# A change to a kernel

A Trainium2 kernel in Tile. Each change is traced through the code before it is run; then its result is given, and at the end why.

## The inputs

From the reference program:

~~~python
kernel_name = 'mk_adaln_d2_jaxref_r4_a226e6'
~~~

The reference program's inputs, by name, type and shape:

~~~text
L0_attn_x: float32 [8, 1024, 256]
L0_attn_W_query: float32 [256, 256]
L0_attn_W_key: float32 [256, 256]
L0_attn_W_value: float32 [256, 256]
L0_attn_W_proj: float32 [256, 256]
L0_attn_b_proj: float32 [256]
L0_ffn_W_r: float32 [256, 256]
L0_ffn_W_k: float32 [256, 256]
L0_ffn_W_v: float32 [256, 256]
L0_ffn_mu_r: float32 [256]
L0_ffn_mu_k: float32 [256]
L0_c: float32 [8, 256]
L0_wmod: float32 [256, 1536]
L1_attn_Wq: float32 [256, 256]
L1_attn_Wk: float32 [256, 256]
L1_attn_Wv: float32 [256, 256]
L1_attn_Wo: float32 [256, 256]
L1_ffn_W: float32 [256, 256]
L1_ffn_b: float32 [256]
L1_ffn_lora_down: float32 [4, 100]
L1_ffn_lora_up: float32 [50, 4]
L1_ffn_down_aux: float32 [100, 256]
L1_ffn_up_aux: float32 [256, 50]
L1_c: float32 [8, 256]
L1_wmod: float32 [256, 1536]
~~~

## The kernel

This version passes the check below.

~~~python
from contextlib import ExitStack
import numpy as np
import concourse.bass as bass
import concourse.tile as tile
from concourse import mybir
from concourse._compat import with_exitstack
from concourse.masks import make_identity
F32 = mybir.dt.float32
F32R = mybir.dt.float32r
BF16 = mybir.dt.bfloat16
AF = mybir.ActivationFunctionType
ALU = mybir.AluOpType
B, T, D, H, DH = 8, 1024, 256, 16, 16
P = 128
NB = T // P
NBIG = -3.0e38
VW = 17
PRIO = 0
HACT = False
HB, YB, PTB, LAG, PAB, SMB = 4, 6, 3, 1, 3, 4
@with_exitstack
def kernel_body(
    ctx: ExitStack,
    tc: tile.TileContext,
    x_in,
    wq0, wk0, wv0, wp0, bp0,
    wr0, wkf0, wvf0, mur0, muk0,
    ct0, wmod0,
    wq1, wk1, wv1, wo1,
    wf1, bf1, ldT, luT, daux, uauxT,
    ct1, wmod1,
    rows, ones, rope,
    out,
    units=None,
):
    nc = tc.nc
    PE, ACT, DVE, POOL, SP = nc.tensor, nc.scalar, nc.vector, nc.gpsimd, nc.sync
    cp = ctx.enter_context(tc.tile_pool(name="cp", bufs=1))
    wp = ctx.enter_context(tc.tile_pool(name="wp", bufs=2))
    sp = ctx.enter_context(tc.tile_pool(name="sp", bufs=2))
    ps = ctx.enter_context(tc.tile_pool(name="ps", bufs=1, space=bass.MemoryType.PSUM))
    dp = ctx.enter_context(tc.tile_pool(name="dp", bufs=1, space=bass.MemoryType.DRAM))
    def pa(name):
        return ps.tile([P, 512], F32, tag="pa", name=name, bufs=PAB)
    def small(name):
        return sp.tile([P, D], F32, tag="small", name=name, bufs=2)
    ident = cp.tile([P, P], F32, tag="ident", name="ident")
    make_identity(nc, ident)
    mask = cp.tile([P, T], BF16, tag="mask", name="mask")
    POOL.memset(mask, 0.0)
    POOL.affine_select(mask[:, T - P :], mask[:, T - P :], [[-1, P]], ALU.is_ge, NBIG,
                       base=0, channel_multiplier=1)
    pw = cp.tile([P, 4], F32, tag="pw", name="pw")
    POOL.memset(pw, -0.5)
    NROW, MROW = 52, 52
    scr = {(l, i, n): dp.tile([4, 2, NROW, 2, T], F32R, tag=f"scr{n}{l}{i}", name=f"scr{n}{l}{i}")
           for l in range(2) for i in range(2) for n in "qk"}
    def init_rows(l, i):
        for n in "qk":
            POOL.dma_start(scr[l, i, n][:, :, 0:4], rows[l, "qk".index(n)])
    qt = [cp.tile([P, 2, T], F32R, tag=f"qt{i}", name=f"qt{i}") for i in range(3)]
    kt = [cp.tile([P, 2, T], F32R, tag=f"kt{i}", name=f"kt{i}") for i in range(2)]
    kz = [cp.tile([P, 2, T], F32R, tag=f"kz{i}", name=f"kz{i}") for i in range(2)]
    vt = [cp.tile([P, NB, 288], F32, tag=f"vt{i}", name=f"vt{i}") for i in range(2)]
    def init_q(i):
        for e in range(2):
            DVE.memset(qt[i][64 * e + 32 : 64 * e + 64].bitcast(F32), 0.0)
    def init_k(i):
        POOL.memset(kz[i].bitcast(F32), 0.0)
        POOL.dma_start(kt[i][MROW::64], ones)
    def init_v(i):
        POOL.memset(vt[i], 0.0)
        DVE.memset(vt[i][:, :, 0 : H * VW].rearrange("p j (h w) -> p j h w", w=VW)[:, :, :, 16:17], 1.0)
    x1 = [dp.tile([T, D], F32, tag=f"x1_{b}", name=f"x1_{b}") for b in range(B)]
    modT, gates, silu = {}, {}, {}
    def mod_start(l, ct):
        c = cp.tile([P, 2, B], F32, tag=f"mod_c{l}", name=f"mod_c{l}")
        SP.dma_start(c, ct.rearrange("(k p) b -> p k b", p=P))
        e = cp.tile([P, 2, B], F32, tag=f"mod_e{l}", name=f"mod_e{l}")
        ACT.activation(e, c, AF.Exp, scale=-1.0)
        DVE.tensor_scalar(e, e, 1.0, None, ALU.add)
        DVE.reciprocal(e, e)
        DVE.tensor_tensor(c, c, e, ALU.mult)
        silu[l] = c
        modT[l] = cp.tile([P, 4, 2, B], F32, tag=f"modT{l}", name=f"modT{l}")
        gates[l] = dp.tile([B, 2, D], F32, tag=f"gates{l}", name=f"gates{l}")
    def mod_part(l, wmod, ch):
        s, m = silu[l], modT[l]
        w = sp.tile([P, 2, D], F32, tag="wst", name=f"wmod{l}_{ch}")
        SP.dma_start(w, wmod.rearrange("(k p) n -> p k n", p=P)[:, :, ch * D : (ch + 1) * D])
        p = pa(f"pmod{l}_{ch}")
        fslot = {0: 0, 1: 1, 3: 2, 4: 3}
        if ch in fslot:
            for f in range(2):
                for k in range(2):
                    PE.matmul(p[:, f * B : (f + 1) * B], w[:, k, f * P : (f + 1) * P], s[:, k, :],
                              start=(k == 0), stop=(k == 1))
            DVE.tensor_scalar(m[:, fslot[ch], :, :], p[:, 0 : 2 * B].rearrange("p (f b) -> p f b", f=2),
                              1.0 if ch in (1, 4) else 0.0, None, ALU.add)
        else:
            for k in range(2):
                PE.matmul(p[:B, :D], s[:, k, :], w[:, k, :], start=(k == 0), stop=(k == 1))
            g = small(f"gate{l}_{ch}")[:B]
            DVE.tensor_copy(g, p[:B, :D])
            a = small(f"gabs{l}_{ch}")[:B]
            DVE.scalar_tensor_tensor(a, g, -1.0, g, ALU.mult, ALU.max)
            DVE.tensor_scalar(a, a, 0.25, None, ALU.max)
            DVE.tensor_scalar(g, g, 0.0, 2.0, ALU.is_ge, ALU.mult)
            DVE.scalar_tensor_tensor(g, g, 1.0, a, ALU.subtract, ALU.mult)
            SP.dma_start(gates[l][:, 0 if ch == 2 else 1, :], g)
    mu = cp.tile([P, 2, 2], F32, tag="mu", name="mu")
    SP.dma_start(mu[:, 0, :], mur0.rearrange("(k p) -> p k", p=P))
    SP.dma_start(mu[:, 1, :], muk0.rearrange("(k p) -> p k", p=P))
    def split(dst, src):
        DVE.tensor_copy(dst[:, 0], src)
        POOL.tensor_tensor(dst[:, 1], src, dst[:, 0].bitcast(F32), ALU.subtract)
    def weight(w, tag, name):
        raw = sp.tile([P, 2, D], F32, tag="wst", name=f"raw_{name}")
        SP.dma_start(raw, w.rearrange("(k p) n -> p k n", p=P))
        hl = wp.tile([P, 2, 2, D], F32R, tag=tag, name=f"w_{name}", bufs=1)
        split(hl, raw)
        return hl
    def gated(raw_src, g_bc, tag, name, scale=None):
        raw = sp.tile([P, 2, D], F32, tag="wst", name=f"rawg_{name}")
        SP.dma_start(raw, raw_src.rearrange("(k p) n -> p k n", p=P))
        wg = sp.tile([P, 2, D], F32, tag="wst", name=f"wg_{name}")
        gb = g_bc.unsqueeze(1).broadcast_to((P, 2, D))
        if scale is None:
            POOL.tensor_tensor(wg, raw, gb, ALU.mult)
        else:
            DVE.scalar_tensor_tensor(wg, raw, scale, gb, ALU.mult, ALU.mult)
        hl = wp.tile([P, 2, 2, D], F32R, tag=tag, name=f"wgs_{name}", bufs=1)
        split(hl, wg)
        return hl
    W = {}
    TERMS = ((0, 0), (0, 1), (1, 0))
    def layer_weights(l):
        if l == 0:
            W["q"], W["k"], W["v"] = (weight(w, t, f"{t}0") for w, t in ((wq0, "wq"), (wk0, "wk"), (wv0, "wv")))
        else:
            W["q"], W["k"], W["v"] = (weight(w, t, f"{t}1") for w, t in ((wq1, "wq"), (wk1, "wk"), (wv1, "wv")))
    def ffn_weights():
        W["r"], W["kf"] = weight(wr0, "wr", "r0"), weight(wkf0, "wkf", "kf0")
    wtot = dp.tile([D, D], F32, tag="wtot", name="wtot")
    def lora_weight():
        ld = small("ld")
        SP.dma_start(ld[:100, 0:4], ldT)
        da = small("da")
        SP.dma_start(da[:100, :], daux)
        p1 = pa("p_l1")
        PE.matmul(p1[:4, :D], ld[:100, 0:4], da[:100, :], start=True, stop=True)
        t1 = small("t1")
        DVE.tensor_copy(t1[:4, :], p1[:4, :D])
        lu = small("lu")
        SP.dma_start(lu[:4, 0:50], luT)
        p2 = pa("p_l2")
        PE.matmul(p2[:50, :D], lu[:4, 0:50], t1[:4, :], start=True, stop=True)
        t2 = small("t2")
        DVE.tensor_copy(t2[:50, :], p2[:50, :D])
        ua = small("ua")
        SP.dma_start(ua[:50, :], uauxT)
        wt = sp.tile([P, 2, D], F32, tag="wst", name="wt")
        SP.dma_start(wt, wf1.rearrange("(k p) n -> p k n", p=P))
        p3 = pa("p_l3")
        for k in range(2):
            PE.matmul(p3[:, k * D : (k + 1) * D], t2[:50, k * P : (k + 1) * P], ua[:50, :], start=True, stop=True)
        DVE.tensor_tensor(wt, wt, p3.rearrange("p (k n) -> p k n", k=2), ALU.add)
        SP.dma_start(wtot.rearrange("(k p) n -> p k n", p=P), wt)
    bias_bc = {}
    def bias_load(l, src):
        t = cp.tile([P, D], F32, tag=f"bias{l}", name=f"bias{l}")
        SP.dma_start(t, src.partition_broadcast(P))
        bias_bc[l] = t
    def layernorm_T(l, which, b, xt, name, ys):
        st = sp.tile([P, 4, 6], F32, tag="st", name=f"st_{name}")
        mv = sp.tile([P, 4, 2], F32, tag="mv", name=f"mv_{name}")
        for j in range(4):
            DVE.bn_stats(st[:, j, :], xt[:, j, :])
            DVE.bn_aggr(mv[:, j, :], st[:, j, :])
        yield
        rs = sp.tile([P, 4], F32, tag="rs", name=f"rs_{name}")
        DVE.tensor_scalar(rs, mv[:, :, 1], 1e-5, None, ALU.add)
        POOL.tensor_tensor(rs, rs, pw, ALU.pow)
        nb = sp.tile([P, 4], F32, tag="nb", name=f"nb_{name}")
        DVE.scalar_tensor_tensor(nb, mv[:, :, 0], -1.0, rs, ALU.mult, ALU.mult)
        xn = sp.tile([P, 4, D], F32, tag="xn", name=f"xn_{name}", bufs=1)
        for j in range(4):
            ACT.activation(xn[:, j, :], xt[:, j, :], AF.Identity, scale=rs[:, j : j + 1], bias=nb[:, j : j + 1])
        yield
        for k in range(2):
            pt = pa(f"ptr_{name}_{k}")
            for j in range(4):
                PE.transpose(pt[:, j * P : (j + 1) * P], xn[:, j, k * P : (k + 1) * P], ident)
            ACT.activation(ys[k], pt, AF.Identity,
                           scale=modT[l][:, 2 * which + 1, k, b : b + 1],
                           bias=modT[l][:, 2 * which, k, b : b + 1])
            yield
    def split_T(ys, name):
        hl = []
        for k in range(2):
            h = sp.tile([P, 512], F32R, tag="h2", name=f"h_{name}_{k}", bufs=HB)
            if HACT:
                ACT.copy(h, ys[k])
            else:
                DVE.tensor_copy(h, ys[k])
            lo = sp.tile([P, 512], F32R, tag="l2", name=f"l_{name}_{k}", bufs=HB)
            POOL.tensor_tensor(lo, ys[k], h.bitcast(F32), ALU.subtract)
            hl.append((h, lo))
        return hl
    def ytile(name):
        return sp.tile([P, 512], F32, tag="y2", name=name, bufs=YB)
    def proj_T(p, w, hl, m):
        with tc.high_priority(offset=PRIO):
            proj_T_(p, w, hl, m)
    def proj_T_(p, w, hl, m):
        n = 0
        for k in range(2):
            for wi, xi in TERMS:
                PE.matmul(p, w[:, wi, k, m * P : (m + 1) * P], hl[k][xi], start=(n == 0), stop=(n == 5))
                n += 1
    def proj_tok(p, w, hl, j):
        with tc.high_priority(offset=PRIO):
            proj_tok_(p, w, hl, j)
    def proj_tok_(p, w, hl, j):
        n = 0
        for k in range(2):
            for wi, xi in TERMS:
                PE.matmul(p, hl[k][xi][:, j * P : (j + 1) * P], w[:, wi, k, :], start=(n == 0), stop=(n == 5))
                n += 1
    def src_x(l, b):
        return x_in[b] if l == 0 else x1[b]
    def load_x(l, b, c, name):
        xt = sp.tile([P, 4, D], F32, tag="x", name=name, bufs=3)
        SP.dma_start(xt, src_x(l, b)[c * 512 : (c + 1) * 512, :].rearrange("(j p) d -> p j d", p=P))
        return xt
    def pre(u):
        l, b = divmod(u, B)
        if b == 0 and u != first:
            layer_weights(l)
            yield
        V = vt[u % 2]
        for c in range(2):
            tok = slice(c * 512, (c + 1) * 512)
            xt = load_x(l, b, c, f"xa_{u}_{c}")
            ys = [ytile(f"ya_{u}_{c}_{k}") for k in range(2)]
            yield from layernorm_T(l, 0, b, xt, f"a_{u}_{c}", ys)
            hl = split_T(ys, f"a_{u}_{c}")
            yield
            if l == 1:
                cs = sp.tile([P, 2, 512], F32, tag="sc", name=f"cs_{u}_{c}", bufs=1)
                SP.dma_start(cs, rope[:, :, tok].rearrange("s p t -> p s t"))
            for m in range(2):
                for n in ("q", "k"):
                    p = pa(f"p{n}_{u}_{c}_{m}")
                    proj_T(p, W[n], hl, m)
                    h = sp.tile([P, 512], F32R, tag="h2", name=f"{n}h_{u}_{c}_{m}", bufs=HB)
                    lo = sp.tile([P, 512], F32R, tag="l2", name=f"{n}l_{u}_{c}_{m}", bufs=HB)
                    if l == 0:
                        raw = ytile(f"raw{n}_{u}_{c}_{m}")
                        ACT.copy(raw, p)
                        DVE.tensor_copy(h, raw)
                        POOL.tensor_tensor(lo, raw, h.bitcast(F32), ALU.subtract)
                    else:
                        sw = ytile(f"sw{n}_{u}_{c}_{m}")
                        DVE.stream_shuffle(sw, p, SWAP)
                        t1 = ytile(f"rt{n}_{u}_{c}_{m}")
                        DVE.tensor_tensor(t1, p, cs[:, 0, :], ALU.mult)
                        POOL.tensor_tensor(sw, sw, cs[:, 1, :], ALU.mult)
                        POOL.tensor_tensor(t1, t1, sw, ALU.add)
                        ACT.copy(h, t1)
                        POOL.tensor_tensor(lo, t1, h.bitcast(F32), ALU.subtract)
                    dst = scr[l, u % 2, n].rearrange("g e r m t -> (g e) r m t")
                    for t, part in enumerate((h, lo, h) if n == "q" else (h, h, lo)):
                        SP.dma_start(dst[:, 4 + 16 * t : 20 + 16 * t, m, tok].bitcast(F32), part.bitcast(F32))
                    yield
            for jj in range(2):
                p = pa(f"pv_{u}_{c}_{jj}")
                for j2 in range(2):
                    proj_tok(p[:, j2 * D : (j2 + 1) * D], W["v"], hl, 2 * jj + j2)
                j0 = 4 * c + 2 * jj
                ACT.copy(
                    V[:, j0 : j0 + 2, 0 : H * VW].rearrange("p j (h w) -> p j h w", w=VW)[:, :, :, 0:DH],
                    p.rearrange("p (j h w) -> p j h w", j=2, w=DH),
                )
                yield
    QK = {}
    def aug(u, g):
        n = len(QK)
        Q, K = QK[u, g] = qt[n % 3], kt[n % 2]
        for e in range(2):
            SP.dma_start(Q[64 * e : 64 * e + NROW].bitcast(F32), scr[u // B, u % 2, "q"][g, e].bitcast(F32))
        return Q, K
    def rowmax(u, g):
        Q, K = aug(u, g)
        src = scr[u // B, u % 2, "k"]
        mx = sp.tile([P, 2, 2, 2, NB], F32, tag="mx", name=f"mx_{u}_{g}")
        for p in range(2):
            Z = kz[p]
            for e in range(2):
                SP.dma_start(Z[64 * e : 64 * e + NROW, e].bitcast(F32), src[g, e, :, p].bitcast(F32))
            if p == 1:
                for e in range(2):
                    SP.dma_start(K[64 * e : 64 * e + NROW].bitcast(F32), src[g, e].bitcast(F32))
            yield
            for i in range(NB):
                n = P * (i + 1)
                nh = 2 if n > 512 else 1
                w = n // nh
                for hf in range(nh):
                    sm = [ps.tile([P, 512], F32, tag="sm", name=f"sm_{u}_{g}_{p}_{i}_{e}_{hf}", bufs=SMB) for e in range(2)]
                    for e in range(2):
                        PE.matmul(sm[e][:, :w], Q[:, p, i * P : (i + 1) * P], Z[:, e, hf * w : (hf + 1) * w],
                                  start=True, stop=True)
                    for e in range(2):
                        dump = sp.tile([P, 512], BF16, tag="dump", name=f"dump_{u}_{g}_{p}_{i}_{e}_{hf}")
                        m0 = T - n + hf * w
                        DVE.tensor_tensor_reduce(dump[:, :w], sm[e][:, :w], mask[:, m0 : m0 + w], -1.0, 3.0e38,
                                                 ALU.add, ALU.min, mx[:, hf, e, p, i : i + 1])
                yield
        for e in range(2):
            DVE.tensor_tensor(mx[:, 0, e, :, 4:NB], mx[:, 0, e, :, 4:NB], mx[:, 1, e, :, 4:NB], ALU.min)
        pt = pa(f"pmx_{u}_{g}")
        PE.transpose(pt[:32, :P], mx[:, 0].rearrange("q e p i -> q (e p i)"), ident)
        mt = sp.tile([32, P], F32R, tag="mt", name=f"mt_{u}_{g}")
        DVE.tensor_copy(mt, pt[:32, :P])
        SP.dma_start(Q[MROW::64].rearrange("e p (i f) -> e (p i) f", f=P).bitcast(F32), mt.bitcast(F32))
    CTX, ANCHOR = {}, [None]
    def attend(u, g):
        kr = NROW + 1
        Q, K = QK[u, g]
        V = vt[u % 2]
        if g == 0:
            CTX[u] = dp.tile([2, 4, P, 512], F32, tag="ctx", name=f"ctx_{u}", bufs=2)
        pend = []
        def flush(pv, c, j, off, pt):
            for i4 in (3, 2, 1, 0):
                h = 8 * (i4 % 2) + 2 * g + i4 // 2
                PE.matmul(pv[32 * i4 : 32 * i4 + 32, off:512], V[:, j, VW * h : VW * h + 32],
                          pt[:, i4, 0 : 512 - off], start=(j == 0), stop=(j == 4 * c + 3))
            if j == 4 * c + 3:
                cu = sp.tile([P, 512], F32, tag="cu", name=f"cu_{u}_{g}_{c}", bufs=2)
                ACT.copy(cu, pv)
                SP.dma_start(CTX[u][c, g], cu)
        for c in range(2):
            pv = ps.tile([P, 512], F32, tag="pv", name=f"pvo_{u}_{g}_{c}", bufs=1)
            for j in range(4 * c + 4):
                off = max(0, P * j - 512 * c)
                w = 512 - off
                pt = sp.tile([P, 4, 512], F32, tag="pt", name=f"pt_{u}_{g}_{c}_{j}", bufs=PTB)
                n = 2 if w <= 256 else 1
                for p0 in range(0, 2, n):
                    st = [pa(f"st_{u}_{g}_{c}_{j}_{p0}_{e}") for e in range(2)]
                    for p in range(p0, p0 + n):
                        for e in range(2):
                            ANCHOR[0] = PE.matmul(
                                      st[e][:, (p - p0) * w : (p - p0 + 1) * w],
                                      K[64 * e : 64 * e + kr, p, j * P : (j + 1) * P],
                                      Q[64 * e : 64 * e + kr, p, 512 * c + off : 512 * c + 512], start=True, stop=True)
                    for e in range(2):
                        ACT.activation(pt[:, 2 * e + p0 : 2 * e + p0 + n, :w],
                                       st[e][:, : n * w].rearrange("k (p q) -> k p q", p=n), AF.Exp, scale=0.25)
                if P * j >= 512 * c:
                    POOL.affine_select(pt[:, :, 0:P], pt[:, :, 0:P], [[0, 4], [1, P]], ALU.is_ge, 0.0,
                                       base=0, channel_multiplier=-1)
                pend.append((pv, c, j, off, pt))
                if len(pend) > LAG:
                    flush(*pend.pop(0))
                yield
        for args in pend:
            flush(*args)
    CARRY = {}
    def post(u, halves=False):
        l, b = divmod(u, B)
        rdr = dp.tile([32, 512], F32, tag="rdr", name=f"rdr_{u}", bufs=2)
        def reciprocals(c0, c1):
            n = 64 * (c1 - c0)
            rec = sp.tile([P, P], F32, tag="rec", name=f"rec_{u}_{c0}")[:n]
            SP.dma_start(rec, CTX[u][c0:c1].rearrange("c g (i r) (a f) -> (c g i) r a f", r=32, f=P)[:, 16])
            DVE.reciprocal(rec, rec)
            SP.dma_start(rdr[16 * c0 : 16 * c1].rearrange("h (a f) -> (h a) f", f=P), rec)
        if not halves:
            reciprocals(0, 2)
        g_bc = sp.tile([P, 2, D], F32, tag="gbc", name=f"gbc_{u}", bufs=1)
        SP.dma_start(g_bc, gates[l][b].partition_broadcast(P))
        if l == 0:
            wo = gated(wp0, g_bc[:, 0], "wo", f"p_{u}")
            wf = gated(wvf0, g_bc[:, 1], "wf", f"v_{u}", scale=0.5)
        else:
            wo = gated(wo1, g_bc[:, 0], "wo", f"o_{u}")
            wf = gated(wtot, g_bc[:, 1], "wf", f"f_{u}")
        bb = sp.tile([P, D], F32, tag="bb", name=f"bb_{u}", bufs=1)
        POOL.tensor_tensor(bb, bias_bc[l], g_bc[:, l], ALU.mult)
        yield
        carry = None
        for c in range(2):
            if halves:
                reciprocals(c, c + 1)
            ctx_n = []
            for p in range(2):
                cx = ytile(f"cx_{u}_{c}_{p}")
                SP.dma_start(cx, CTX[u][c].rearrange("g (e p r) t -> p (g e) r t", p=2, r=32)[p, :, 0:DH])
                rb = ytile(f"rb_{u}_{c}_{p}")
                SP.dma_start(rb, rdr.rearrange("(c g e p) t -> c p (g e) t", c=2, g=4, e=2)[c, p]
                             .rearrange("h (o t) -> h o t", o=1).broadcast_to((8, DH, 512)))
                POOL.tensor_tensor(rb, cx, rb, ALU.mult)
                ctx_n.append(rb)
            yield
            hl = split_T(ctx_n, f"c_{u}_{c}")
            yield
            xt = load_x(l, b, c, f"xb_{u}_{c}")
            POOL.tensor_tensor(xt, xt, bb.unsqueeze(1).broadcast_to((P, 4, D)), ALU.add) if l == 0 else None
            for jj in range(2):
                p = pa(f"po_{u}_{c}_{jj}")
                for j2 in range(2):
                    proj_tok(p[:, j2 * D : (j2 + 1) * D], wo, hl, 2 * jj + j2)
                xs = xt[:, 2 * jj : 2 * jj + 2, :].rearrange("p j d -> p (j d)")
                DVE.tensor_tensor(xs, xs, p, ALU.add)
                yield
            ys = [ytile(f"yf_{u}_{c}_{k}") for k in range(2)]
            yield from layernorm_T(l, 1, b, xt, f"f_{u}_{c}", ys)
            if l == 0:
                new = sp.tile([P, 2, 1], F32, tag="carry", name=f"carry_{u}_{c}")
                for k in range(2):
                    ACT.copy(new[:, k, :], ys[k][:, 511:512])
                ds_ = []
                for k in range(2):
                    d = ytile(f"d_{u}_{c}_{k}")
                    DVE.tensor_tensor(d[:, 1:512], ys[k][:, 1:512], ys[k][:, 0:511], ALU.subtract)
                    if c == 0:
                        DVE.tensor_copy(d[:, 0:1], ys[k][:, 0:1])
                    else:
                        DVE.tensor_tensor(d[:, 0:1], ys[k][:, 0:1], carry[:, k, :], ALU.subtract)
                    ds_.append(d)
                carry = new
                yield
                mixed = []
                for s_ in range(2):
                    mixed.append([])
                    for k in range(2):
                        h = sp.tile([P, 512], F32R, tag="h2", name=f"mh_{u}_{c}_{s_}_{k}", bufs=HB)
                        lo = sp.tile([P, 512], F32R, tag="l2", name=f"ml_{u}_{c}_{s_}_{k}", bufs=HB)
                        t = ds_[k] if s_ == 1 else ytile(f"mx_{u}_{c}_{k}")
                        DVE.scalar_tensor_tensor(t, ds_[k], mum1[:, s_, k : k + 1], ys[k], ALU.mult, ALU.add)
                        DVE.tensor_copy(h, t)
                        POOL.tensor_tensor(lo, t, h.bitcast(F32), ALU.subtract)
                        mixed[s_].append((h, lo))
                    yield
                    if s_ == 0:
                        sig = sp.tile([P, 4, D], F32, tag="sc", name=f"sig_{u}_{c}", bufs=1)
                        for jj in range(2):
                            p = pa(f"pr_{u}_{c}_{jj}")
                            for j2 in range(2):
                                proj_tok(p[:, j2 * D : (j2 + 1) * D], W["r"], mixed[0], 2 * jj + j2)
                            ACT.activation(sig[:, 2 * jj : 2 * jj + 2, :], p.rearrange("p (j d) -> p j d", j=2),
                                           AF.Tanh, scale=0.5)
                            yield
                kas = []
                for m in range(2):
                    p = pa(f"pk_{u}_{c}_{m}")
                    proj_T(p, W["kf"], mixed[1], m)
                    kr_ = ytile(f"kr_{u}_{c}_{m}")
                    ACT.activation(kr_, p, AF.Relu)
                    POOL.tensor_tensor(kr_, kr_, kr_, ALU.mult)
                    kas.append(kr_)
                    yield
                hl = split_T(kas, f"k_{u}_{c}")
                yield
                for jj in range(2):
                    p = pa(f"pf_{u}_{c}_{jj}")
                    for j2 in range(2):
                        proj_tok(p[:, j2 * D : (j2 + 1) * D], wf, hl, 2 * jj + j2)
                    xs = xt[:, 2 * jj : 2 * jj + 2, :].rearrange("p j d -> p (j d)")
                    ss = sig[:, 2 * jj : 2 * jj + 2, :].rearrange("p j d -> p (j d)")
                    DVE.scalar_tensor_tensor(ss, ss, 1.0, p, ALU.add, ALU.mult)
                    POOL.tensor_tensor(xs, xs, ss, ALU.add)
                    yield
                SP.dma_start(x1[b][c * 512 : (c + 1) * 512, :].rearrange("(j p) d -> p j d", p=P), xt)
            else:
                hl = split_T(ys, f"f_{u}_{c}")
                POOL.tensor_tensor(xt, xt, bb.unsqueeze(1).broadcast_to((P, 4, D)), ALU.add)
                yield
                for jj in range(2):
                    p = pa(f"pf_{u}_{c}_{jj}")
                    for j2 in range(2):
                        proj_tok(p[:, j2 * D : (j2 + 1) * D], wf, hl, 2 * jj + j2)
                    xs = xt[:, 2 * jj : 2 * jj + 2, :].rearrange("p j d -> p (j d)")
                    DVE.tensor_tensor(xs, xs, p, ALU.add)
                    yield
                SP.dma_start(out[b, c * 512 : (c + 1) * 512, :].rearrange("(j p) d -> p j d", p=P), xt)
    SWAP = [(i // 16) * 16 + (i % 16 + 8) % 16 for i in range(32)]
    seq = list(range(2 * B)) if units is None else units
    first = seq[0]
    mum1 = cp.tile([P, 2, 2], F32, tag="mum1", name="mum1")
    def run(gen):
        n = 0
        for _ in gen:
            n += 1
        return n
    def chain(*gens):
        for g_ in gens:
            if g_ is not None:
                yield from g_
    def setup():
        init_v(1)
        for ch in (2, 3, 4, 5):
            mod_part(0, wmod0, ch)
            yield
        DVE.tensor_scalar(mum1, mu, -1.0, None, ALU.add)
        bias_load(0, bp0)
        bias_load(1, bf1)
        ffn_weights()
        yield
        init_rows(0, 1)
        for i in range(2):
            init_rows(1, i)
        mod_start(1, ct1)
        for ch in range(6):
            mod_part(1, wmod1, ch)
            yield
        lora_weight()
        yield
    init_v(0)
    init_q(0)
    for i in range(2):
        init_k(i)
    mod_start(0, ct0)
    layer_weights(0)
    for ch in (1, 0):
        mod_part(0, wmod0, ch)
    init_rows(0, 0)
    run(pre(first))
    run(rowmax(first, 0))
    init_q(1)
    init_q(2)
    LEAD = 16
    PINM, PINS = False, True
    POST0, POST1, PRE0, PRE1 = 22, 52, 2, 22
    NPIECE = {("pre", 0): 22, ("pre", 1): 22, ("post", 0): 37, ("post", 1): 23}
    class Stream:
        def __init__(self, gen, t0, t1, n, pin):
            self.pin = pin
            self.gen, self.t0, self.t1, self.n, self.done, self.live = gen, t0, t1, n, 0, True
        def advance(self, t):
            if self.pin and ANCHOR[0] is not None:
                with tc.issue_after(ANCHOR[0].ins):
                    self.emit(t)
            else:
                self.emit(t)
        def emit(self, t):
            want = (t + 1 - self.t0) * self.n / (self.t1 - self.t0) if t + 1 < self.t1 else 10**9
            while self.live and self.done < want:
                if next(self.gen, 0) is None:
                    self.done += 1
                else:
                    self.live = False
    def mstream(u, g):
        yield from rowmax(u, g)
    streams = [Stream(setup(), 0, 24, 12, False)]
    for s, u in enumerate(seq):
        for g in range(4):
            t = 48 * s + 12 * g - LEAD
            if s or g:
                streams.append(Stream(mstream(u, g), t, t + 12, 18, PINM))
        if s > 0:
            streams.append(Stream(post(seq[s - 1]), 48 * s + POST0, 48 * s + POST1, NPIECE["post", seq[s - 1] // B], PINS))
        if s + 1 < len(seq):
            streams.append(Stream(pre(seq[s + 1]), 48 * s + PRE0, 48 * s + PRE1, NPIECE["pre", seq[s + 1] // B], PINS))
    streams.sort(key=lambda x: x.t0)
    for st in streams:
        if st.t0 < 0:
            st.t0, st.t1 = 0, max(st.t1, 4)
    t = 0
    for u in seq:
        for g in range(4):
            for _ in attend(u, g):
                for st in streams:
                    if st.live and st.t0 <= t:
                        st.advance(t)
                t += 1
    for st in streams:
        run(st.gen)
    run(post(seq[-1], True))
def _rows():
    sl = (2.0 ** (-8.0 * np.arange(1, H + 1, dtype=np.float32) / np.float32(H))).astype(np.float32)
    m, ex = np.frexp(sl.astype(np.float64))
    hi = np.ldexp(np.round(m * 4096.0) / 4096.0, ex)
    lo = sl.astype(np.float64) - hi
    pos = np.arange(T, dtype=np.float64)
    a = np.zeros((2, 2, 4, 2, 4, 2, T), np.float64)
    for g in range(4):
        for e in range(2):
            for p in range(2):
                h = 8 * p + 2 * g + e
                for r, s in ((0, hi[h]), (2, lo[h])):
                    a[0, 0, g, e, r, p] = s
                    a[0, 0, g, e, r + 1, p] = -pos
                    a[0, 1, g, e, r, p] = pos
                    a[0, 1, g, e, r + 1, p] = s
    return a.astype(np.float32)
def _rope():
    inv = (np.float32(1.0) / np.float32(10000.0) ** (np.arange(0, DH, 2, dtype=np.float32) / np.float32(DH))).astype(np.float32)
    fr = np.outer(np.arange(T, dtype=np.float32), inv).astype(np.float32)
    emb = np.concatenate([fr, fr], axis=-1)
    cos, sin = np.cos(emb).T, np.sin(emb).T
    sin = sin * np.where(np.arange(DH) < DH // 2, -1.0, 1.0)[:, None]
    return np.ascontiguousarray(np.stack([np.tile(cos, (8, 1)), np.tile(sin, (8, 1))]).astype(np.float32))
def _consts():
    return ("rows", _rows()), ("ones", np.ones((2, 2, T), np.float32)), ("rope", _rope())
_INS = [
    ("x_in", "L0_attn_x", False),
    ("wq0", "L0_attn_W_query", False), ("wk0", "L0_attn_W_key", False), ("wv0", "L0_attn_W_value", False),
    ("wp0", "L0_attn_W_proj", False), ("bp0", "L0_attn_b_proj", False),
    ("wr0", "L0_ffn_W_r", True), ("wkf0", "L0_ffn_W_k", True), ("wvf0", "L0_ffn_W_v", True),
    ("mur0", "L0_ffn_mu_r", False), ("muk0", "L0_ffn_mu_k", False),
    ("ct0", "L0_c", True), ("wmod0", "L0_wmod", False),
    ("wq1", "L1_attn_Wq", True), ("wk1", "L1_attn_Wk", True), ("wv1", "L1_attn_Wv", True), ("wo1", "L1_attn_Wo", True),
    ("wf1", "L1_ffn_W", True), ("bf1", "L1_ffn_b", False),
    ("ldT", "L1_ffn_lora_down", True), ("luT", "L1_ffn_lora_up", True),
    ("daux", "L1_ffn_down_aux", False), ("uauxT", "L1_ffn_up_aux", True),
    ("ct1", "L1_c", True), ("wmod1", "L1_wmod", False),
]
def kernel(**inputs):
    import concourse.bacc as bacc
    from concourse.bass_utils import run_bass_kernel_spmd
    nc = bacc.Bacc("TRN2", target_bir_lowering=False, num_devices=1)
    arrays, args = {}, []
    for arg, name, flip in _INS:
        a = np.asarray(inputs[name])
        a = np.ascontiguousarray(a.T if flip else a)
        arrays[f"in_{arg}_dram"] = a
        args.append(nc.dram_tensor(f"in_{arg}_dram", a.shape, mybir.dt.from_np(a.dtype), kind="ExternalInput").ap())
    for arg, a in _consts():
        arrays[f"in_{arg}_dram"] = a
        args.append(nc.dram_tensor(f"in_{arg}_dram", a.shape, F32, kind="ExternalInput").ap())
    args.append(nc.dram_tensor("out_0_dram", (B, T, D), F32, kind="ExternalOutput").ap())
    with tile.TileContext(nc, schedule_with_timeline_sim=True) as tc:
        kernel_body(tc, *args)
    r = run_bass_kernel_spmd(nc, [arrays], core_ids=[0])
    return r.results[0]["out_0_dram"]
~~~

## The check

Each version is built for the chip and then run in the instruction-level simulator with its race detector on. The run must end, and the outputs must be finite and agree with the reference within bounds. A version can fail by a data race, a semaphore race, a deadlock, NaN or inf, wrong values, a read of memory that it has not written, or a refusal by the build. The simulator fills memory that was never written with NaN and refuses most reads of bytes that still belong to an earlier tile. Tile gives a tile its slot at its first write; tiles of one tag take their slots in the order in which the code first writes them, while other ready work may be reordered; a deadlock over slots is found when the kernel is built. The race detector takes semaphore waits and drains, with what follows from them, as order. Queue order serves between TensorE's matmuls and transposes, except in the row-tile case below; on another engine it does not order a compute instruction's write after an earlier compute instruction's read, whatever the distance. It also counts as data races, when nothing orders them, two engines on one PSUM bank and 32-partition quadrant, reads included; two matmuls from different row tiles of one tiling mode into one bank and quadrant; and two Pool instructions in which different Q7 cores both read or both write the same 16 partitions, the cores being counted from each operand's start partition. A wait on an engine's compute instruction covers its earlier compute instructions. Most reads of SBUF or PSUM bytes last written under another tensor's name are refused, padding included.

## Change 1, to the kernel above

~~~diff
--- before.py
+++ after.py
@@ -17,6 +17,7 @@
 VW = 17
 PRIO = 0
 HACT = False
+GW = 4752.0
 HB, YB, PTB, LAG, PAB, SMB = 4, 6, 3, 1, 3, 4
 @with_exitstack
 def kernel_body(
@@ -46,9 +47,9 @@
         return sp.tile([P, D], F32, tag="small", name=name, bufs=2)
     ident = cp.tile([P, P], F32, tag="ident", name="ident")
     make_identity(nc, ident)
-    mask = cp.tile([P, T], BF16, tag="mask", name="mask")
+    mask = cp.tile([P, 512], BF16, tag="mask", name="mask")
     POOL.memset(mask, 0.0)
-    POOL.affine_select(mask[:, T - P :], mask[:, T - P :], [[-1, P]], ALU.is_ge, NBIG,
+    POOL.affine_select(mask[:, 512 - P :], mask[:, 512 - P :], [[-1, P]], ALU.is_ge, NBIG,
                        base=0, channel_multiplier=1)
     pw = cp.tile([P, 4], F32, tag="pw", name="pw")
     POOL.memset(pw, -0.5)
@@ -293,37 +294,43 @@
     def rowmax(u, g):
         Q, K = aug(u, g)
         src = scr[u // B, u % 2, "k"]
-        mx = sp.tile([P, 2, 2, 2, NB], F32, tag="mx", name=f"mx_{u}_{g}")
         for p in range(2):
-            Z = kz[p]
             for e in range(2):
-                SP.dma_start(Z[64 * e : 64 * e + NROW, e].bitcast(F32), src[g, e, :, p].bitcast(F32))
-            if p == 1:
-                for e in range(2):
-                    SP.dma_start(K[64 * e : 64 * e + NROW].bitcast(F32), src[g, e].bitcast(F32))
-            yield
-            for i in range(NB):
-                n = P * (i + 1)
-                nh = 2 if n > 512 else 1
-                w = n // nh
-                for hf in range(nh):
-                    sm = [ps.tile([P, 512], F32, tag="sm", name=f"sm_{u}_{g}_{p}_{i}_{e}_{hf}", bufs=SMB) for e in range(2)]
-                    for e in range(2):
-                        PE.matmul(sm[e][:, :w], Q[:, p, i * P : (i + 1) * P], Z[:, e, hf * w : (hf + 1) * w],
-                                  start=True, stop=True)
-                    for e in range(2):
-                        dump = sp.tile([P, 512], BF16, tag="dump", name=f"dump_{u}_{g}_{p}_{i}_{e}_{hf}")
-                        m0 = T - n + hf * w
-                        DVE.tensor_tensor_reduce(dump[:, :w], sm[e][:, :w], mask[:, m0 : m0 + w], -1.0, 3.0e38,
-                                                 ALU.add, ALU.min, mx[:, hf, e, p, i : i + 1])
-                yield
+                SP.dma_start(kz[p][64 * e : 64 * e + NROW, e].bitcast(F32), src[g, e, :, p].bitcast(F32))
         for e in range(2):
-            DVE.tensor_tensor(mx[:, 0, e, :, 4:NB], mx[:, 0, e, :, 4:NB], mx[:, 1, e, :, 4:NB], ALU.min)
-        pt = pa(f"pmx_{u}_{g}")
-        PE.transpose(pt[:32, :P], mx[:, 0].rearrange("q e p i -> q (e p i)"), ident)
-        mt = sp.tile([32, P], F32R, tag="mt", name=f"mt_{u}_{g}")
-        DVE.tensor_copy(mt, pt[:32, :P])
-        SP.dma_start(Q[MROW::64].rearrange("e p (i f) -> e (p i) f", f=P).bitcast(F32), mt.bitcast(F32))
+            SP.dma_start(K[64 * e : 64 * e + NROW].bitcast(F32), src[g, e].bitcast(F32))
+        yield 1
+        for c in range(2):
+            mx = sp.tile([P, 2, 2, 4], F32, tag="mx", name=f"mx_{u}_{g}_{c}")
+            if c == 1:
+                ml = sp.tile([P, 2, 2, 4], F32, tag="mlo", name=f"mlo_{u}_{g}")
+            for p in range(2):
+                for i in range(4):
+                    n = P * (4 * c + i + 1)
+                    w = n // (c + 1)
+                    for hf in range(c + 1):
+                        sm = ps.tile([P, 2, 512], F32, tag="sm", name=f"sm_{u}_{g}_{p}_{c}_{i}_{hf}", bufs=2)
+                        for e in range(2):
+                            PE.matmul(sm[:, e, :w], Q[:, p, (4 * c + i) * P : (4 * c + i + 1) * P],
+                                      kz[p][:, e, hf * w : (hf + 1) * w], start=True, stop=True)
+                        if hf < c:
+                            for e in range(2):
+                                DVE.tensor_reduce(ml[:, p, e, i:i+1], sm[:, e, :w], mybir.AxisListType.X, ALU.max)
+                        else:
+                            for e in range(2):
+                                dump = sp.tile([P, 512], BF16, tag="dump", name=f"dump_{u}_{g}_{p}_{c}_{i}_{e}")
+                                DVE.tensor_tensor_reduce(dump[:, :w], sm[:, e, :w], mask[:, 512 - w :], -1.0, 3.0e38,
+                                                         ALU.add, ALU.min, mx[:, p, e, i : i + 1])
+                    yield n / P
+            if c == 1:
+                DVE.scalar_tensor_tensor(mx, ml, -1.0, mx, ALU.mult, ALU.min)
+            pt = pa(f"pmx_{u}_{g}_{c}")
+            PE.transpose(pt[:16, :P], mx.rearrange("q p e i -> q (p e i)"), ident)
+            mt = sp.tile([16, P], F32R, tag="mt", name=f"mt_{u}_{g}_{c}")
+            DVE.tensor_copy(mt, pt[:16, :P])
+            for p in range(2):
+                SP.dma_start(Q[MROW::64, p, c * 512 : (c + 1) * 512].bitcast(F32), mt[8 * p : 8 * p + 8].bitcast(F32))
+            yield 1
     CTX, ANCHOR = {}, [None]
     def attend(u, g):
         kr = NROW + 1
@@ -365,7 +372,7 @@
                 pend.append((pv, c, j, off, pt))
                 if len(pend) > LAG:
                     flush(*pend.pop(0))
-                yield
+                yield max(w, 200) / GW
         for args in pend:
             flush(*args)
     CARRY = {}
@@ -532,12 +539,11 @@
     run(rowmax(first, 0))
     init_q(1)
     init_q(2)
-    LEAD = 16
-    PINM, PINS = False, True
-    POST0, POST1, PRE0, PRE1 = 22, 52, 2, 22
+    LEAD, PINM, PINS = 1.3, False, True
+    POST0, POST1, PRE0, PRE1 = 1.8, 4.3, 0.2, 1.8
     NPIECE = {("pre", 0): 22, ("pre", 1): 22, ("post", 0): 37, ("post", 1): 23}
     class Stream:
-        def __init__(self, gen, t0, t1, n, pin):
+        def __init__(self, gen, t0, t1, n, pin=False):
             self.pin = pin
             self.gen, self.t0, self.t1, self.n, self.done, self.live = gen, t0, t1, n, 0, True
         def advance(self, t):
@@ -547,36 +553,32 @@
             else:
                 self.emit(t)
         def emit(self, t):
-            want = (t + 1 - self.t0) * self.n / (self.t1 - self.t0) if t + 1 < self.t1 else 10**9
+            want = (t - self.t0) * self.n / (self.t1 - self.t0) if t < self.t1 else 10**9
             while self.live and self.done < want:
-                if next(self.gen, 0) is None:
-                    self.done += 1
+                step = next(self.gen, 0)
+                if step == 0:
+                    self.live = False
                 else:
-                    self.live = False
-    def mstream(u, g):
-        yield from rowmax(u, g)
-    streams = [Stream(setup(), 0, 24, 12, False)]
+                    self.done += step or 1
+    streams = [Stream(setup(), 0, 2, 12)]
     for s, u in enumerate(seq):
         for g in range(4):
-            t = 48 * s + 12 * g - LEAD
+            t = 4 * s + g - LEAD
             if s or g:
-                streams.append(Stream(mstream(u, g), t, t + 12, 18, PINM))
+                streams.append(Stream(rowmax(u, g), t, t + 1, 75, PINM))
         if s > 0:
-            streams.append(Stream(post(seq[s - 1]), 48 * s + POST0, 48 * s + POST1, NPIECE["post", seq[s - 1] // B], PINS))
+            streams.append(Stream(post(seq[s - 1]), 4 * s + POST0, 4 * s + POST1, NPIECE["post", seq[s - 1] // B], PINS))
         if s + 1 < len(seq):
-            streams.append(Stream(pre(seq[s + 1]), 48 * s + PRE0, 48 * s + PRE1, NPIECE["pre", seq[s + 1] // B], PINS))
+            streams.append(Stream(pre(seq[s + 1]), 4 * s + PRE0, 4 * s + PRE1, NPIECE["pre", seq[s + 1] // B], PINS))
     streams.sort(key=lambda x: x.t0)
-    for st in streams:
-        if st.t0 < 0:
-            st.t0, st.t1 = 0, max(st.t1, 4)
-    t = 0
+    t = 0.0
     for u in seq:
         for g in range(4):
-            for _ in attend(u, g):
+            for step in attend(u, g):
+                t += step
                 for st in streams:
-                    if st.live and st.t0 <= t:
+                    if st.live and st.t0 < t:
                         st.advance(t)
-                t += 1
     for st in streams:
         run(st.gen)
     run(post(seq[-1], True))
~~~

### Trace

**Step 1. The hunks in order.**
- `GW = 4752.0` is a new divisor for time steps.
- `mask` shrinks from [P, 1024] to [P, 512] BF16, with its triangle in the last 128 columns.
- `rowmax` is rewritten. All `kz` loads and the `kt` load now sit before the first yield, and the loop runs over c, p, i, hf. `sm` is [P, 2, 512] with bufs=2, `mx` is [P, 2, 2, 4], tag `mlo` is new, and `mt` is [16, P]. The `Q` row 52 write is split by c and p.
- `attend` yields `max(w, 200) / GW`.
- The stream times change units: `LEAD` 1.3, `POST0..1` 1.8 to 4.3, `PRE0..1` 0.2 to 1.8, and `rowmax` weight 75. `emit` sums the yielded weights.

**Step 2. PSUM space.** `sm` at [P, 2, 512] F32 is 4096 bytes, two banks, times 2 slots: 4 banks. `pa` takes 3 and `pv` 1, so the total is 8 of 8. Each matmul writes `sm[:, e, :w]` with w ≤ 512, inside one bank. DVE reads bank e after its matmul under Tile's dependencies. SBUF shrinks: `mask` loses 1024 bytes and `mlo` adds two tiny slots.

**Step 3. Is the masked maximum still right?** For c=0, i=0: n=w=128 and `mask[:, 384:]` is the triangle. For c=0, i=3: w=512 and the whole mask is used. For c=1, i=0: n=640 and w=320. The hf=0 pass covers keys 0..319, all before query 512, so no mask is needed. The hf=1 pass covers 320..639 with `mask[:, 192:]`, whose last 128 columns are keys 512..639, the diagonal. For c=1, i=3: w=512 and both halves fit. `ml` holds +max and `mx` holds −max; `scalar_tensor_tensor(mx, ml, -1.0, mx, ALU.mult, ALU.min)` gives min(−ml, mx). The arithmetic holds.

**Step 4. Are `ml`, `mx` and `mt` written before they are read?** For c=1, every (p, e, i) of `ml` is written at hf=0 and every one of `mx` at hf=1. The transpose gives 16 rows in (p, e, i) order. `mt[8 * p : 8 * p + 8]` is (e, i) by 128, which is 1024 elements, and `Q[MROW::64, p, c*512:(c+1)*512]` is 2 by 512, the same order and count. The old DMA also paired different shapes, though there the last dimensions agreed; the printed lines do not show how the builder splits this one. `tensor_reduce` from PSUM on DVE along the free axis is legal by engine and memory; its argument order is not shown.

**Step 5. Time units.** One `attend` has for c=0 the weights 512+384+256+200 = 1352, and for c=1 4·512+1352 = 3400. The sum is 4752, so one group is exactly 1.0. The `rowmax` weights are 1 + 2·(1+2+3+4) + 1 + 2·(5+6+7+8) + 1 = 75, matching. Exhaustion returns 0 from `next(self.gen, 0)`, and no yield is 0.

**Step 6. Is each `rowmax` finished before its `attend`?** For (s, g), t1 = 4s+g−0.3 and `attend` starts at 4s+g. At the first t past t1, `want` is 10**9, so it is finished and `QK[u, g]` exists. `pre(seq[1])` ends at 1.8 and `rowmax` for it begins at 2.7. `setup` runs `init_v(1)` at t=0.108, before `pre` begins past 0.2, and `init_rows(0, 1)` near t=0.9, before 2.7. These orders close.

**Step 7. `post` spilling into the next unit.** `post` ends at 4s+4.3 and the next `pre` starts at 4s+4.2. At the step t=.242 in the new unit, `post` wants 2.442·37/2.5 = 36.1, so all 37 pieces are out before `pre` emits its first; only the final store remains. Tag `x` has 3 slots, with at most three live. `CTX` of the older unit is last read near 3.1. No slot cycle appears.

**Step 8. Are `qt`, `kt` and `kz` free when a new `rowmax` starts?** `Q, K = QK[u, g] = qt[n % 3], kt[n % 2]`. The stream for n starts at t0 = n−1.3, while `attend` of n−2 runs over [n−2, n−1]. So the stream opens 0.3 before that `attend` ends. `qt` has three buffers, so `Q` is clear of n−2. `kt` has two: n and n−2 share one. Formerly the `K` load sat under `if p == 1:`, after about half of the 18 pieces. With a lead of 16 steps, that was step 12n−16+6 = 12(n−1)+2, after `attend` n−2 had ended at 12(n−1). Now
`SP.dma_start(K[64 * e : 64 * e + NROW].bitcast(F32), src[g, e].bitcast(F32))`
precedes the first `yield 1`. Which `attend` steps come after it?

**Step 9. The first trip by hand.** Unit 0, g=2 has n=2, `kt[0]` and t0 = 0.7. `attend(0, 0)` uses n=0, `kt[0]`. Its t after c=0 is 0.285; after c=1, j=0..3 it is .392, .500, .608, .715. At .715 > 0.7 the stream advances with want = .015·75 ≈ 1.1 and its first segment is emitted, the `K` load included. Then `attend(0, 0)` emits j=4..7 of c=1, reading `K[64 * e : 64 * e + kr, p, j * P : ...]`. Tile follows the traced order, so these matmuls wait for the new load: there is no race, but the keys are group 2's under group 0's `Q`. The same tensor name means no stale-tile refusal. Every later group repeats this.

**Step 10. What values result?** In layer 0 the position rows give s_q·k − q·s_k. For p=0, e=0, group 0 is head 0 with slope 2^-0.5 = .707, and group 2 is head 4 with slope 2^-2.5 = .177. At q = k = 1000 the term is 707 − 177 = 530, where matching slopes give 0. The subtracted maximum in row 52 is that of the right keys, near the plain q·k size. `AF.Exp, scale=0.25` then gets about 132, above the fp32 limit near 88.7. The result is inf, on the causal side, so `affine_select` keeps it.

**Step 11. Does it reach the output?** `flush` multiplies inf by `V`: the column of ones gives an infinite denominator and the others ±inf or NaN. `DVE.reciprocal(rec, rec)` gives 0, and `POOL.tensor_tensor(rb, cx, rb, ALU.mult)` forms inf·0 = NaN. It goes through the projection into `x1` and on into `out`.

**Step 12. Weighing.** The early `K` load is certain, since the traced order fixes it on every schedule, and it is met in the first `attend`. Its effect should be inf out of the exponential, then NaN; finite wrong values would be seen only if the exponential saturated. A build refusal of the reshaped DMA or the reduce call is possible but unsupported by the lines. The forecast is a failure by inf or NaN.

Verdict before the run: it produces NaN or inf (chance of passing: 4 in 100).

### Result

The version produced NaN or inf.

~~~text
NonfiniteError: dt.float32@st_0_0_1_4_0_0_1091_set:[[512, 128], [1, 512]]_acted has 84 nonfinite elements, 0.128173828125%
~~~

## Trying a fix

Step 9 found it. The name `st_0_0_1_4_0_0` reads as unit 0, group 0, c=1, j=4, p0=0, e=0, the first key block after the early load; 128 by 512 is its shape at w=512, and 84 of 65536 is the printed percentage.

~~~diff
--- before.py
+++ after.py
@@ -298,6 +298,4 @@
             for e in range(2):
                 SP.dma_start(kz[p][64 * e : 64 * e + NROW, e].bitcast(F32), src[g, e, :, p].bitcast(F32))
-        for e in range(2):
-            SP.dma_start(K[64 * e : 64 * e + NROW].bitcast(F32), src[g, e].bitcast(F32))
         yield 1
         for c in range(2):
@@ -306,4 +304,7 @@
                 ml = sp.tile([P, 2, 2, 4], F32, tag="mlo", name=f"mlo_{u}_{g}")
             for p in range(2):
+                if c == 1 and p == 1:
+                    for e in range(2):
+                        SP.dma_start(K[64 * e : 64 * e + NROW].bitcast(F32), src[g, e].bitcast(F32))
                 for i in range(4):
                     n = P * (4 * c + i + 1)
~~~

The load now follows weight 1 + 20 + 1 + 26 = 48, reached 0.64 after the stream opens. The old `attend` ends at 0.3, where `want` is 22.5; the new one begins at 1.3. The source stays intact until a later `pre`, and no tile is added. A fault in later groups could still be hidden, but the `qt`, `kz` and `vt` lifetimes recount clean, so a pass is likely. Chance of passing: 88 in 100.

The patched version passed the check.

The run confirms that with the `K` load at c=1, p=1 the check passes; the patched version was not run on a chip. The patch cures the fault: the last traced matmul of `attend` n−2 now precedes the load. It gives up only that load's earlier place. A place after the c=0 half, at weight 22, would also come after the last read of `K` in that `attend`, but with less margin (not run).

## Why change 1 failed

`kt` has two buffers, so groups n and n−2 share one, and the traced order decides which keys a later read gets. That rule comes from the code, with Tile keeping the order of accesses to one tile.

Before the change the load under `if p == 1:` came at step 14 for n=2, after steps 0 to 11 of `attend(0, 0)`.

At k=639, q=512 the mismatched position term is about 452 − 91 = 361; times 0.25 that is 90, above fp32's limit near 88.7. So the first infs likely lie at k>q, before `affine_select` removes them. A chip would execute the same order and use the wrong keys (not run).

The trace in hindsight. Steps 8 and 9 decided it and named the right cause and the first `attend` steps to read the wrong keys, c=1 from j=4.

Step 10's 530 and 132 recompute, but q = k = 1000 lies in j=7. The message stops at j=4, where the diagonal's position term reaches only 639·0.530·0.25 ≈ 85. Step 11's NaN in the output was therefore never reached in that run.

The counts 4752 and 75 recompute, and so do the 37 pieces of `post`.

The doubts in steps 4 and 12 about the reshaped DMA and `tensor_reduce` are settled: the patched version keeps both and passes. The trace named no second fault, and the run showed none.

To carry over. When a load moves earlier in a generator whose emission is interleaved with its consumer, compute the emission time of the load against the last traced read of the buffer it reuses. Tile keeps the traced order of conflicting accesses to one tile, so a too-early overwrite of a reused tile shows as wrong data and not as a race.
